# A change to a kernel

A Trainium2 kernel in Tile for eight cores. Each change is traced through the code before it is run; then its result is given, and at the end why.

## The inputs

From the reference program:

~~~python
kernel_name = 'mk_xattn_ffn_d1_seqx_r4_7472c3'
~~~

The reference program's inputs, by name, type and shape, before any split over the cores:

~~~text
x: bfloat16 [64, 128, 512]
ctx_2048: bfloat16 [64, 128, 512]
L0_xattn_Wq: bfloat16 [512, 2048]
L0_xattn_Wk: bfloat16 [512, 512]
L0_xattn_Wv: bfloat16 [512, 512]
L0_xattn_Wo: bfloat16 [2048, 512]
L0_xattn_q_norm_w: bfloat16 [128]
L0_xattn_k_norm_w: bfloat16 [128]
L0_ffn_gate_w: bfloat16 [12, 512]
L0_ffn_w1: bfloat16 [12, 64, 512]
L0_ffn_w2: bfloat16 [12, 512, 64]
L0_ffn_w3: bfloat16 [12, 64, 512]
~~~

## The kernel

This version passes the check below. Lines that stand in the diff are not repeated here, as marked.

~~~python
import concourse.bass as bass
import concourse.tile as tile
from concourse import mybir
from concourse.libnrt import PhysicalAddress, get_dma_mask_from_physical, logical_to_physical_core_id
BF = mybir.dt.bfloat16
F32 = mybir.dt.float32
HF = mybir.dt.float16
U32 = mybir.dt.uint32
ACT = mybir.ActivationFunctionType
ALU = mybir.AluOpType
AX = mybir.AxisListType
P = 128
NB = 8
H = 16
G = 4
D = 512
KT_N = 4
E = 12
F = 64
NF = 6
CAP = 854
GROUPS = [list(range(8))]
POOL = mybir.EngineType.Pool
SP = mybir.EngineType.SP
def input_shard_spec():
    dp = (("core_a", "core_b", "hbm"), None, None)
    return {"x": dp, "ctx_2048": dp}
def kernel(tc, ins, outs):
    nc = tc.nc
    out = outs[0]
    x_d, c_d = ins["x"], ins["ctx_2048"]
    wq_d, wk_d, wv_d, wo_d = (ins["L0_xattn_" + n] for n in ("Wq", "Wk", "Wv", "Wo"))
# ... lines 33 to 39 stand in the diff
            return es.enter_context(tc.tile_pool(name=name, bufs=bufs, **k))
        cst = pool("cst")
        wp = pool("wp")
        big = pool("big")
        tmp = pool("tmp", bufs=2)
        ps = pool("ps", bufs=2, space=bass.MemoryType.PSUM)
        nc.scalar.preload_act_table_set("natural_log_exp_and_others")
        ident = cst.tile([P, P], BF, name="ident")
        identh = cst.tile([P, P], HF, name="identh")
        ones = cst.tile([P, P], BF, name="ones")
        tri = cst.tile([P, P], BF, name="tri")
        nc.vector.memset(ones[:], 1.0)
        nc.gpsimd.affine_select(ident[:], ones[:], pattern=[[-1, P]], compare_op=ALU.is_equal,
                                fill=0.0, base=0, channel_multiplier=1)
        nc.vector.tensor_copy(identh[:], ident[:])
        nc.gpsimd.affine_select(tri[:], ones[:], pattern=[[1, P]], compare_op=ALU.is_gt,
                                fill=0.0, base=0, channel_multiplier=-1)
        esel = cst.tile([P, NF, 2, F], BF, name="esel")
        onesw = cst.tile([P, NF, 2, F], BF, name="onesw")
# ... lines 59 to 107 stand in the diff
            return ps.tile([P, 4, P], dt, name="tr", tag="tr", bufs=2)
        def rsqrt(dst, src, scale, eps):
            n = src.shape[-1]
# ... lines 111 to 130 stand in the diff
                nc.scalar.activation(junk[:], kp[:, g * P:(g + 1) * P], ACT.Square, accum_out=ssk[:, g:g + 1])
            rk = tmp.tile([P, G], F32, name="rk", tag="rk")
            rsqrt(rk[:], ssk[:], 1.0 / P, eps6)
# ... lines 134 to 154 stand in the diff
                layernorm(xn[:], xb[:, b, :])
                xp = tr_ps()
# ... lines 157 to 232 stand in the diff
            xn = tmp.tile([P, D], HF, name="xn", tag="xn")
# ... lines 234 to 403 stand in the diff
                zero = logical_to_physical_core_id(arm.logical - rank)
                zpa = PhysicalAddress.from_phys(zero)
                mask = get_dma_mask_from_physical(me.phys, zero)
                if rank == 0:
                    cc.wait_entry_barrier(synchronizes=[land[:]])
                    tot_inc = 0
# ... lines 410 to 420 stand in the diff
~~~

## The check

Each version is built for the chip and then run in the instruction-level simulator with its race detector on. The run must end, and the outputs must be finite and agree with the reference within bounds. A version can fail by a data race, a semaphore race, a deadlock, NaN or inf, wrong values, a read of memory that it has not written, or a refusal by the build. The simulator fills memory that was never written with NaN and refuses most reads of bytes that still belong to an earlier tile. Tile gives a tile its slot at its first write; tiles of one tag take their slots in the order in which the code first writes them, while other ready work may be reordered; a deadlock over slots is found when the kernel is built.

## Change 1, to the kernel above

~~~diff
--- before.py
+++ after.py
@@ -33,7 +33,6 @@
     gw_d = ins["L0_ffn_gate_w"]
     w1_d, w2_d, w3_d = (ins["L0_ffn_w%d" % i] for i in (1, 2, 3))
     pid = nc.vector.partition_id()
-    land = nc.dram_tensor("land", [7, NB, P, D], BF, kind="Internal")
     from contextlib import ExitStack
     with ExitStack() as es:
         def pool(name, bufs=1, **k):
@@ -59,49 +58,67 @@
         nc.vector.memset(onesw[:], 1.0)
         nc.gpsimd.affine_select(esel[:], onesw[:], pattern=[[-2, NF], [-1, 2], [0, F]],
                                 compare_op=ALU.is_equal, fill=0.0, base=0, channel_multiplier=1)
-        ones1 = cst.tile([1, P], F32, name="ones1")
-        nc.vector.memset(ones1[:], 1.0)
         iota12 = cst.tile([P, E], F32, name="iota12")
         nc.gpsimd.iota(iota12[:], pattern=[[1, E]], base=0, channel_multiplier=0,
                        allow_small_or_imprecise_dtypes=True)
-        mtab = cst.tile([1, 16], F32, name="mtab")
-        nc.vector.memset(mtab[:], 0.0)
-        nc.vector.memset(mtab[:, 0:8], 1.0)
-        maskr = cst.tile([1, 8], F32, name="maskr")
-        nc.vector.tensor_copy(maskr[:], mtab[:, bass.ds(8 - pid, 8)])
+        onesh = cst.tile([8, P], HF, name="onesh")
+        nc.vector.memset(onesh[:], 1.0)
+        before = cst.tile([8, P], HF, name="before")
+        nc.vector.tensor_copy(before[:], tri[0:8, bass.ds(pid, 1)].broadcast_to([8, P]))
         eps6 = cst.tile([P, 1], F32, name="eps6")
         nc.vector.memset(eps6[:], 1e-6)
         eps5 = cst.tile([P, 1], F32, name="eps5")
         nc.vector.memset(eps5[:], 1e-5)
-        ctxs = []
-        for b in range(NB):
-            ctxs.append(tmp.tile([P, D], BF, name="ctx", tag="ctx", bufs=4))
-        wk = wp.tile([P, KT_N, D], BF, name="wk")
-        wv = wp.tile([P, KT_N, D], BF, name="wv")
+        blob = wp.tile([P, 28672], BF, name="blob", tag="blob")
+        wo = blob[:, 0:8192].rearrange("p (h n) -> p h n", h=H)
+        kT = blob[:, 8192:12288].bitcast(HF).rearrange("p (b g d) -> p b g d", b=NB, g=G)
+        vv = blob[:, 12288:16384].bitcast(HF).rearrange("p (b n) -> p b n", b=NB)
+        wk = blob[:, 16384:18432].rearrange("p (k n) -> p k n", k=KT_N)
+        wv = blob[:, 18432:20480].rearrange("p (k n) -> p k n", k=KT_N)
+        q1 = blob[:, 20480:28672].bitcast(HF).rearrange("p (h t) -> p h t", h=H)
+        q0 = wp.tile([P, H, 512], HF, name="q0", tag="q0")
+        qTs = [q0[:], q1]
+        stg = wp.tile([P, 8192], BF, name="stg", tag="stg")
+        ctx = stg[:, 0:4096].rearrange("p (b n) -> p b n", b=NB)
+        xTs = [stg[:, 4096 + 2048 * i:6144 + 2048 * i].bitcast(HF).rearrange("p (k t) -> p k t", k=KT_N) for i in range(2)]
         wq = wp.tile([P, KT_N, H * P], BF, name="wq", tag="wq")
-        wo = wp.tile([P, H, D], BF, name="wo")
         xb = big.tile([P, NB, D], BF, name="xb")
-        nc.sync.dma_start(ctxs[0][:], c_d[0])
-        nc.sync.dma_start(wk[:], wk_d[:, :].rearrange("(k p) n -> p k n", p=P))
-        nc.sync.dma_start(ctxs[1][:], c_d[1])
-        nc.sync.dma_start(wv[:], wv_d[:, :].rearrange("(k p) n -> p k n", p=P))
-        for b in range(2, 4):
-            nc.sync.dma_start(ctxs[b][:], c_d[b])
-        nc.sync.dma_start(xb[:, 0:4, :], x_d[0:4].rearrange("b s d -> s b d"))
+        def ld_wq(eng, j):
+            eng.dma_start(wq[:, :, j * 512:(j + 1) * 512],
+                          wq_d[:, j * 512:(j + 1) * 512].rearrange("(k p) n -> p k n", p=P))
+        def ld3(eng, dst, src, lo, n):
+            eng.dma_start(dst[:, lo:lo + n, :], src[lo:lo + n].rearrange("b s d -> s b d"))
+        nc.scalar.dma_start(xb[:, 0, :], x_d[0])
+        nc.sync.dma_start(ctx[:, 0, :], c_d[0])
+        nc.sync.dma_start(wk, wk_d[:, :].rearrange("(k p) n -> p k n", p=P))
+        ld3(nc.scalar, xb, x_d, 1, 3)
+        ld_wq(nc.scalar, 0)
+        ld3(nc.sync, ctx, c_d, 1, 3)
+        nc.sync.dma_start(wv, wv_d[:, :].rearrange("(k p) n -> p k n", p=P))
         qw = cst.tile([P, 2], BF, name="qw")
         nc.gpsimd.dma_start(qw[:, 0:1], ins["L0_xattn_q_norm_w"][:].rearrange("(p o) -> p o", o=1))
         nc.gpsimd.dma_start(qw[:, 1:2], ins["L0_xattn_k_norm_w"][:].rearrange("(p o) -> p o", o=1))
-        for j in range(4):
-            nc.sync.dma_start(wq[:, :, j * 512:(j + 1) * 512],
-                              wq_d[:, j * 512:(j + 1) * 512].rearrange("(k p) n -> p k n", p=P))
-        for b in range(4, 8):
-            nc.sync.dma_start(ctxs[b][:], c_d[b])
-        nc.sync.dma_start(xb[:, 4:8, :], x_d[4:8].rearrange("b s d -> s b d"))
-        nc.sync.dma_start(wo[:], wo_d[:, :].rearrange("(h p) n -> p h n", p=P))
+        ld_wq(nc.sync, 1)
+        ld3(nc.sync, ctx, c_d, 4, 4)
+        ld_wq(nc.sync, 2)
+        ld3(nc.sync, xb, x_d, 4, 4)
+        ld_wq(nc.sync, 3)
+        nc.sync.dma_start(wo, wo_d[:, :].rearrange("(h p) n -> p h n", p=P))
         gwn = cst.tile([E, D], BF, name="gwn")
         nc.sync.dma_start(gwn[:], gw_d[:, :])
         wqk = cst.tile([P, 1], F32, name="wqk")
         nc.vector.scalar_tensor_tensor(wqk[:], qw[:, 0:1], P ** -0.5, qw[:, 1:2], ALU.mult, ALU.mult)
+        def load_raw(wd, which):
+            if which == 2:
+                r = tmp.tile([P, KT_N, E, F], BF, name="wraw2", tag="wraw", bufs=2)
+                for k in range(KT_N):
+                    nc.sync.dma_start(r[:, k, :, :], wd[:, k * P:(k + 1) * P, :].rearrange("e p f -> p e f"))
+            else:
+                r = tmp.tile([P, NF, D], BF, name="wraw", tag="wraw", bufs=2)
+                nc.sync.dma_start(r[:], wd[:, :, :].rearrange("e f h -> (e f) h").rearrange("(i p) h -> p i h", p=P))
+            return r
+        r1 = load_raw(w1_d, 1)
+        r3 = load_raw(w3_d, 3)
         def mm_ps():
             return ps.tile([P, 512], F32, name="mm", tag="mm", bufs=2)
         def tr_ps(dt=HF):
@@ -111,20 +128,24 @@
             t = tmp.tile([P, 16], F32, name="rs", tag="rs", bufs=4)
             nc.scalar.activation(t[:, :n], src, ACT.Ln, bias=eps[:], scale=scale)
             nc.scalar.activation(dst, t[:, :n], ACT.Exp, scale=-0.5)
-        kT = big.tile([P, NB, G, P], HF, name="kT")
-        vv = big.tile([P, NB, D], HF, name="vv")
+        def layernorm(dst, src):
+            st = tmp.tile([P, 6], F32, name="st", tag="st")
+            mv = tmp.tile([P, 2], F32, name="mv", tag="mv")
+            nc.vector.bn_stats(st[:], src)
+            nc.vector.bn_aggr(mv[:], st[:])
+            rstd = tmp.tile([P, 1], F32, name="rstd", tag="rstd")
+            rsqrt(rstd[:], mv[:, 1:2], 1.0, eps5)
+            nc.vector.tensor_scalar(dst, src, mv[:, 0:1], rstd[:, 0:1], ALU.subtract, ALU.mult)
         def kv(b):
             cT_p = tr_ps(BF)
             for k in range(KT_N):
-                nc.tensor.transpose(cT_p[:, k, :], ctxs[b][:, k * P:(k + 1) * P], ident[:])
+                nc.tensor.transpose(cT_p[:, k, :], ctx[:, b, k * P:(k + 1) * P], ident[:])
             cT = tmp.tile([P, KT_N, P], BF, name="cT", tag="cT", bufs=2)
             nc.vector.tensor_copy(cT[:], cT_p[:])
+            yield 0.3
             kp = mm_ps()
             for k in range(KT_N):
                 nc.tensor.matmul(kp[:], cT[:, k, :], wk[:, k, :], start=k == 0, stop=k == KT_N - 1)
-            vp = mm_ps()
-            for k in range(KT_N):
-                nc.tensor.matmul(vp[:], cT[:, k, :], wv[:, k, :], start=k == 0, stop=k == KT_N - 1)
             ssk = tmp.tile([P, G], F32, name="ssk", tag="ssk")
             junk = tmp.tile([P, P], BF, name="junk", tag="junk")
             for g in range(G):
@@ -134,21 +155,19 @@
             kn = tmp.tile([P, G, P], HF, name="kn", tag="kn")
             nc.vector.tensor_tensor(kn[:], kp[:].rearrange("p (g d) -> p g d", g=G),
                                     rk[:, :].unsqueeze(2).broadcast_to([P, G, P]), ALU.mult)
+            yield 1.0
+            vp = mm_ps()
+            for k in range(KT_N):
+                nc.tensor.matmul(vp[:], cT[:, k, :], wv[:, k, :], start=k == 0, stop=k == KT_N - 1)
             nc.scalar.copy(vv[:, b, :], vp[:])
+            yield 1.0
             kT_p = tr_ps()
             for g in range(G):
                 nc.tensor.transpose(kT_p[:, g, :], kn[:, g, :], identh[:])
             nc.vector.tensor_scalar(kT[:, b, :, :], kT_p[:], wqk[:, 0:1], None, ALU.mult)
-        def layernorm(dst, src):
-            st = tmp.tile([P, 6], F32, name="st", tag="st")
-            mv = tmp.tile([P, 2], F32, name="mv", tag="mv")
-            nc.vector.bn_stats(st[:], src)
-            nc.vector.bn_aggr(mv[:], st[:])
-            rstd = tmp.tile([P, 1], F32, name="rstd", tag="rstd")
-            rsqrt(rstd[:], mv[:, 1:2], 1.0, eps5)
-            nc.vector.tensor_scalar(dst, src, mv[:, 0:1], rstd[:, 0:1], ALU.subtract, ALU.mult)
+            yield 0.3
         def xnorm(hf):
-            xT = tmp.tile([P, KT_N, 512], HF, name="xT", tag="xT", bufs=2)
+            xT = xTs[hf]
             for j in range(4):
                 b = hf * 4 + j
                 xn = tmp.tile([P, D], HF, name="xn", tag="xn")
@@ -157,76 +176,90 @@
                 for k in range(KT_N):
                     nc.tensor.transpose(xp[:, k, :], xn[:, k * P:(k + 1) * P], identh[:])
                 nc.vector.tensor_copy(xT[:, :, j * P:(j + 1) * P], xp[:])
-            return xT
-        qTs = [tmp.tile([P, H, 512], HF, name="qT", tag="qh") for i in range(2)]
-        ssq = [ps.tile([P, 4, H], F32, name="ssq", tag="sm", bufs=1) for i in range(1)]
-        ssq_sb = [big.tile([P, 4, H], F32, name="ssqs%d" % i) for i in range(2)]
+                yield 0.3
         rqs = [big.tile([P, 4, H], F32, name="rq%d" % i) for i in range(2)]
-        def qhead(hf, xT, h):
-            qp = mm_ps()
-            for k in range(KT_N):
-                nc.tensor.matmul(qp[:], wq[:, k, h * P:(h + 1) * P], xT[:, k, :], start=k == 0, stop=k == KT_N - 1)
-            q = qTs[hf]
-            nc.scalar.copy(q[:, h, :], qp[:])
-            sq = tmp.tile([P, 512], BF, name="sq", tag="sq", bufs=3)
-            nc.gpsimd.tensor_tensor(sq[:], q[:, h, :], q[:, h, :], ALU.mult)
-            sp = ps.tile([P, 4], F32, name="sm", tag="sm", bufs=1)
-            for j in range(4):
-                nc.tensor.matmul(sp[:, j:j + 1], sq[:, j * P:(j + 1) * P], ones[:, 0:1], start=True, stop=True)
-            nc.vector.tensor_copy(ssq_sb[hf][:, :, h], sp[:])
-        def qnorm(hf):
-            t = tmp.tile([P, 4 * H], F32, name="qn", tag="qn")
-            nc.scalar.activation(t[:], ssq_sb[hf][:].rearrange("p a b -> p (a b)"), ACT.Ln, bias=eps6[:], scale=1.0 / P)
-            nc.scalar.activation(rqs[hf][:].rearrange("p a b -> p (a b)"), t[:], ACT.Exp, scale=-0.5)
-        def attn(b):
+        def qgroup(hf, g):
+            q, xT = qTs[hf], xTs[hf]
+            sqs = []
+            sp = None
+            for i in range(5):
+                if i < 4:
+                    h = 4 * g + i
+                    qp = mm_ps()
+                    for k in range(KT_N):
+                        nc.tensor.matmul(qp[:], wq[:, k, h * P:(h + 1) * P], xT[:, k, :], start=k == 0, stop=k == KT_N - 1)
+                    nc.scalar.copy(q[:, h, :], qp[:])
+                    sq = tmp.tile([P, 512], BF, name="sq", tag="sq", bufs=3)
+                    nc.gpsimd.tensor_tensor(sq[:], q[:, h, :], q[:, h, :], ALU.mult)
+                    sqs.append(sq)
+                if i:
+                    if sp is None:
+                        sp = ps.tile([P, 4, 4], F32, name="ssq", tag="sm", bufs=1)
+                    for j in range(4):
+                        nc.tensor.matmul(sp[:, j, i - 1:i], sqs[i - 1][:, j * P:(j + 1) * P], ones[:, 0:1],
+                                         start=True, stop=True)
+                yield 1.1 if i < 4 else 0.2
+            t = tmp.tile([P, 4, 4], F32, name="qn", tag="qn")
+            nc.scalar.activation(t[:], sp[:], ACT.Ln, bias=eps6[:], scale=1.0 / P)
+            nc.scalar.activation(rqs[hf][:, :, 4 * g:4 * g + 4], t[:], ACT.Exp, scale=-0.5)
+        def score(b, g):
             hf, j = divmod(b, 4)
             q, rq = qTs[hf], rqs[hf]
-            oT = tmp.tile([P, H, P], HF, name="oT", tag="oT", bufs=2)
-            for g in range(G):
-                sp = ps.tile([P, 4, P], F32, name="sc", tag="sc", bufs=2)
-                for i in range(4):
-                    nc.tensor.matmul(sp[:, i, :], q[:, g * 4 + i, j * P:(j + 1) * P], kT[:, b, g, :],
-                                     start=True, stop=True)
-                mx = tmp.tile([P, 4], F32, name="mx", tag="mx", bufs=3)
-                nc.vector.tensor_reduce(mx[:], sp[:], AX.X, ALU.max)
-                nb = tmp.tile([P, 4], F32, name="nb", tag="nb", bufs=3)
-                nc.vector.scalar_tensor_tensor(nb[:], mx[:], -1.0, rq[:, j, g * 4:g * 4 + 4], ALU.mult, ALU.mult)
-                pr = tmp.tile([P, 4, P], HF, name="pr", tag="pr", bufs=3)
-                sm = tmp.tile([P, 4], F32, name="sme", tag="sme", bufs=3)
-                for i in range(4):
-                    nc.scalar.activation(pr[:, i, :], sp[:, i, :], ACT.Exp, bias=nb[:, i:i + 1],
-                                         scale=rq[:, j, g * 4 + i:g * 4 + i + 1], accum_out=sm[:, i:i + 1])
-                rs = tmp.tile([P, 4], F32, name="rsm", tag="rsm", bufs=3)
-                nc.vector.reciprocal(rs[:], sm[:])
-                pn = tmp.tile([P, 4, P], HF, name="pn", tag="pn", bufs=3)
-                nc.gpsimd.tensor_tensor(pn[:], pr[:], rs[:, :].unsqueeze(2).broadcast_to([P, 4, P]), ALU.mult)
-                pp = tr_ps()
-                for i in range(4):
-                    nc.tensor.transpose(pp[:, i, :], pn[:, i, :], identh[:])
-                pT = tmp.tile([P, 4, P], HF, name="pT", tag="pT", bufs=3)
-                nc.vector.tensor_copy(pT[:], pp[:])
-                op = ps.tile([P, 512], F32, name="op", tag="op", bufs=1)
-                nc.tensor.matmul(op[:], vv[:, b, g * P:(g + 1) * P], pT[:].rearrange("p a b -> p (a b)"),
+            sp = ps.tile([P, 4, P], F32, name="sc", tag="sc", bufs=2)
+            for i in range(4):
+                nc.tensor.matmul(sp[:, i, :], q[:, g * 4 + i, j * P:(j + 1) * P], kT[:, b, g, :],
                                  start=True, stop=True)
-                nc.vector.tensor_copy(oT[:, g * 4:(g + 1) * 4, :].rearrange("p a b -> p (a b)"), op[:])
-            return oT
-        x1 = big.tile([P, NB, D], F32, name="x1")
-        xn2T = big.tile([P, KT_N, NB * P], HF, name="xn2T")
-        gwT = cst.tile([P, KT_N, E], BF, name="gwT")
+            mx = tmp.tile([P, 4], F32, name="mx", tag="mx", bufs=4)
+            nc.vector.tensor_reduce(mx[:], sp[:], AX.X, ALU.max)
+            nb = tmp.tile([P, 4], F32, name="nb", tag="nb", bufs=4)
+            nc.vector.scalar_tensor_tensor(nb[:], mx[:], -1.0, rq[:, j, g * 4:g * 4 + 4], ALU.mult, ALU.mult)
+            pr = tmp.tile([P, 4, P], HF, name="pr", tag="pr", bufs=3)
+            sm = tmp.tile([P, 4], F32, name="sme", tag="sme", bufs=4)
+            for i in range(4):
+                nc.scalar.activation(pr[:, i, :], sp[:, i, :], ACT.Exp, bias=nb[:, i:i + 1],
+                                     scale=rq[:, j, g * 4 + i:g * 4 + i + 1], accum_out=sm[:, i:i + 1])
+            return pr, sm
+        def normp(pr, sm):
+            rs = tmp.tile([P, 4], F32, name="rsm", tag="rsm", bufs=4)
+            nc.vector.reciprocal(rs[:], sm[:])
+            pn = tmp.tile([P, 4, P], HF, name="pn", tag="pn", bufs=3)
+            nc.gpsimd.tensor_tensor(pn[:], pr[:], rs[:, :].unsqueeze(2).broadcast_to([P, 4, P]), ALU.mult)
+            return pn
+        def transp(pn):
+            pp = tr_ps()
+            for i in range(4):
+                nc.tensor.transpose(pp[:, i, :], pn[:, i, :], identh[:])
+            pT = tmp.tile([P, 4, P], HF, name="pT", tag="pT", bufs=2)
+            nc.vector.tensor_copy(pT[:], pp[:])
+            return pT
+        def pv(b, g, pT, oT):
+            op = ps.tile([P, 512], F32, name="op", tag="op", bufs=1)
+            nc.tensor.matmul(op[:], vv[:, b, g * P:(g + 1) * P], pT[:].rearrange("p a b -> p (a b)"),
+                             start=True, stop=True)
+            nc.vector.tensor_copy(oT[:, g * 4:(g + 1) * 4, :].rearrange("p a b -> p (a b)"), op[:])
         logit = big.tile([P, NB, E], F32, name="logit")
         Msel = big.tile([P, NB, 2, E], BF, name="Msel")
         rw = big.tile([P, NB, 2], F32, name="rw")
         Srun = big.tile([P, NB + 1, 2 * E], BF, name="Srun")
         nc.vector.memset(Srun[:, 0, :], 0.0)
+        gpad = big.tile([P, NB, P], BF, name="gpad")
+        nc.gpsimd.memset(gpad[:], 0.0)
+        gwT = cst.tile([P, KT_N, E], BF, name="gwT")
         def gate_T():
             gp = tr_ps(BF)
             for k in range(KT_N):
                 nc.tensor.transpose(gp[:, k, 0:E], gwn[:, k * P:(k + 1) * P], ident[0:E, 0:E])
             nc.vector.tensor_copy(gwT[:], gp[:, :, 0:E])
+            yield 0.2
+        if8 = big.tile([P, NB, 2], F32, name="if8")
+        m8 = big.tile([P, NB, 8], F32, name="m8")
+        i8 = big.tile([P, NB, 8], U32, name="i8")
         def wo_ln(b, oT):
             wp_ = mm_ps()
             for h in range(H):
                 nc.tensor.matmul(wp_[:], oT[:, h, :], wo[:, h, :], start=h == 0, stop=h == H - 1)
+                if h % 4 == 3 and h < 15:
+                    yield 1.05
             nc.vector.tensor_tensor(x1[:, b, :], wp_[:], xb[:, b, :], ALU.add)
             xf = tmp.tile([P, D], F32, name="xf", tag="xf")
             layernorm(xf[:], x1[:, b, :])
@@ -234,170 +267,247 @@
             nc.scalar.copy(xn[:], xf[:])
             xl = tmp.tile([P, D], HF, name="xl", tag="xl")
             nc.gpsimd.tensor_tensor(xl[:], xf[:], xn[:], ALU.subtract)
+            yield 1.05
+            yield 0
             xp = tr_ps()
             for k in range(KT_N):
                 nc.tensor.transpose(xp[:, k, :], xn[:, k * P:(k + 1) * P], identh[:])
             nc.vector.tensor_copy(xn2T[:, :, b * P:(b + 1) * P], xp[:])
+            yield 0.3
             xp = tr_ps()
             for k in range(KT_N):
                 nc.tensor.transpose(xp[:, k, :], xl[:, k * P:(k + 1) * P], identh[:])
-            xlT = tmp.tile([P, KT_N, P], HF, name="xlT", tag="pT", bufs=3)
-            nc.vector.tensor_copy(xlT[:], xp[:])
-            lp = ps.tile([P, E], F32, name="sm", tag="sm", bufs=1)
+            xlT = tmp.tile([P, KT_N, P], HF, name="xlT", tag="xlT", bufs=2)
+            nc.scalar.copy(xlT[:], xp[:])
+            yield 0.3
+            lp = ps.tile([P, E], F32, name="lg", tag="op", bufs=1)
             for k in range(KT_N):
                 nc.tensor.matmul(lp[:], xn2T[:, k, b * P:(b + 1) * P], gwT[:, k, :], start=k == 0, stop=False)
             for k in range(KT_N):
                 nc.tensor.matmul(lp[:], xlT[:, k, :], gwT[:, k, :], start=False, stop=k == KT_N - 1)
             lg = logit[:, b, :]
             nc.vector.tensor_copy(lg, lp[:])
-            m8 = tmp.tile([P, 8], F32, name="m8", tag="m8")
-            i8 = tmp.tile([P, 8], U32, name="i8", tag="i8")
-            nc.vector.max(m8[:], lg)
-            nc.vector.max_index(i8[:], m8[:], lg)
-            if8 = tmp.tile([P, 2], F32, name="if8", tag="if8")
-            nc.vector.tensor_copy(if8[:], i8[:, 0:2])
-            for s in range(2):
-                nc.vector.tensor_scalar(Msel[:, b, s, :], iota12[:], if8[:, s:s + 1], None, ALU.is_equal)
-            d = tmp.tile([P, 1], F32, name="dl", tag="dl")
-            nc.vector.tensor_tensor(d[:], m8[:, 1:2], m8[:, 0:1], ALU.subtract)
-            e = tmp.tile([P, 2], F32, name="el", tag="el")
-            nc.scalar.activation(e[:, 0:1], d[:], ACT.Exp)
-            nc.vector.tensor_scalar(e[:, 1:2], e[:, 0:1], 1.0, None, ALU.add)
-            nc.vector.reciprocal(rw[:, b, 0:1], e[:, 1:2])
-            nc.vector.tensor_tensor(rw[:, b, 1:2], rw[:, b, 0:1], e[:, 0:1], ALU.mult)
-            nc.vector.tensor_tensor(Srun[:, b + 1, :], Srun[:, b, :], Msel[:, b, :, :].rearrange("p s e -> p (s e)"), ALU.add)
+            nc.vector.max(m8[:, b, :], lg)
+            nc.vector.max_index(i8[:, b, :], m8[:, b, :], lg)
+            yield 0.2
+        def route(b0, n):
+            s = slice(b0, b0 + n)
+            nc.vector.tensor_copy(if8[:, s, :], i8[:, s, 0:2])
+            nc.vector.tensor_tensor(Msel[:, s].rearrange("p b s e -> p (b s) e"),
+                                    iota12[:].unsqueeze(1).broadcast_to([P, 2 * n, E]),
+                                    if8[:, s, :].rearrange("p b s -> p (b s)").unsqueeze(2).broadcast_to([P, 2 * n, E]),
+                                    ALU.is_equal)
+            for b in range(b0, b0 + n):
+                nc.vector.tensor_tensor(Srun[:, b + 1, :], Srun[:, b, :], Msel[:, b].rearrange("p s e -> p (s e)"), ALU.add)
+        def route_w(b0, n):
+            s = slice(b0, b0 + n)
+            d = tmp.tile([P, NB, 2], F32, name="dl", tag="dl")
+            nc.vector.tensor_tensor(d[:, 0:n, 0], m8[:, s, 1], m8[:, s, 0], ALU.subtract)
+            nc.scalar.activation(d[:, 0:n, 1], d[:, 0:n, 0], ACT.Exp)
+            nc.vector.tensor_scalar(d[:, 0:n, 0], d[:, 0:n, 1], 1.0, None, ALU.add)
+            nc.vector.reciprocal(rw[:, s, 0], d[:, 0:n, 0])
+            nc.vector.tensor_tensor(rw[:, s, 1], rw[:, s, 0], d[:, 0:n, 1], ALU.mult)
         w2T = big.tile([P, NF, D], BF, name="w2T")
-        def load_raw(wd, which):
-            if which == 2:
-                r = tmp.tile([P, KT_N, E, F], BF, name="wraw2", tag="wraw", bufs=2)
-                for k in range(KT_N):
-                    nc.sync.dma_start(r[:, k, :, :], wd[:, k * P:(k + 1) * P, :].rearrange("e p f -> p e f"))
-            else:
-                r = tmp.tile([P, NF, D], BF, name="wraw", tag="wraw", bufs=2)
-                nc.sync.dma_start(r[:], wd[:, :, :].rearrange("e f h -> (e f) h").rearrange("(i p) h -> p i h", p=P))
-            return r
         def ffn_w13(r, wT):
             for i in range(NF):
                 tp = tr_ps(BF)
                 for k in range(KT_N):
                     nc.tensor.transpose(tp[:, k, :], r[:, i, k * P:(k + 1) * P], ident[:])
-                nc.any.tensor_copy(wT[:, :, i * P:(i + 1) * P], tp[:])
+                nc.scalar.copy(wT[:, :, i * P:(i + 1) * P], tp[:])
+                yield 0.3
         def ffn_w2(r):
             for i in range(NF):
                 tp = tr_ps(BF)
                 for k in range(KT_N):
                     nc.tensor.transpose(tp[:, k, :], r[:, k, 2 * i:2 * i + 2, :].rearrange("p e f -> p (e f)"), ident[:])
-                nc.any.tensor_copy(w2T[:, i, :], tp[:].rearrange("p a b -> p (a b)"))
-        for b in range(4):
-            kv(b)
-        xT0 = xnorm(0)
-        for h in range(H):
-            qhead(0, xT0, h)
-        qnorm(0)
-        r1 = load_raw(w1_d, 1)
-        r3 = load_raw(w3_d, 3)
-        for b in range(4, 8):
-            kv(b)
-        xT1 = xnorm(1)
-        gate_T()
-        oTs = {}
-        for b in range(4):
-            oTs[b] = attn(b)
-            for h in range(4 * b, 4 * b + 4):
-                qhead(1, xT1, h)
-            if b:
-                wo_ln(b - 1, oTs.pop(b - 1))
-        qnorm(1)
-        for b in range(4, 8):
-            oTs[b] = attn(b)
-            wo_ln(b - 1, oTs.pop(b - 1))
-            if b == 4:
-                w13T = wp.tile([P, 2, KT_N, NF * P], BF, name="w13T", tag="wq")
-                w1T, w3T = w13T[:, 0], w13T[:, 1]
-                ffn_w13(r1, w1T)
-                ffn_w13(r3, w3T)
-                r2 = load_raw(w2_d, 2)
-            if b == 6:
-                ffn_w2(r2)
-        wo_ln(7, oTs.pop(7))
-        cp = ps.tile([P, 2 * E], F32, name="sm", tag="sm", bufs=1)
-        nc.tensor.matmul(cp[:], ones[:], Srun[:, NB, :], start=True, stop=True)
-        mine = cst.tile([1, 2 * E], F32, name="mine")
-        every = cst.tile([1, 8, 2 * E], F32, name="every")
-        nc.vector.tensor_copy(mine[:], cp[0:1, :])
-        with tc.collective(replica_groups=GROUPS, shared_outs=[every[:]], sems=1) as cc:
-            (recv,) = cc.sems
-            inc = cc.remote_dma_broadcast_einops(every[:], mine[:], remote_sem=recv, repeat="R p f -> S p R f")
-            cc.wait_inc(recv, inc, acquire=[every[:]])
-        pos = big.tile([P, NB, 2 * E], F32, name="pos")
-        pp_ = ps.tile([P, NB, 2 * E], F32, name="sm", tag="sm", bufs=1)
-        for b in range(NB):
-            nc.tensor.matmul(pp_[:, b, :], ones[:], Srun[:, b, :], start=True, stop=False)
-            nc.tensor.matmul(pp_[:, b, :], tri[:], Msel[:, b, :, :].rearrange("p s e -> p (s e)"), start=False, stop=True)
-        nc.vector.tensor_copy(pos[:], pp_[:])
-        hTs = [tmp.tile([P, NF, 512], BF, name="hT", tag="qh") for i in range(2)]
-        def stage1(hf):
+                nc.scalar.copy(w2T[:, i, :], tp[:].rearrange("p a b -> p (a b)"))
+                yield 0.3
+        def stage1(hf, hT, bank):
             for i in range(NF):
-                ap_ = mm_ps()
+                ap_ = bank()
                 for k in range(KT_N):
                     nc.tensor.matmul(ap_[:], w1T[:, k, i * P:(i + 1) * P], xn2T[:, k, hf * 512:(hf + 1) * 512],
                                      start=k == 0, stop=k == KT_N - 1)
                 a = tmp.tile([P, 512], BF, name="a", tag="sq", bufs=3)
                 nc.scalar.copy(a[:], ap_[:])
-                bp = mm_ps()
+                yield 1.05
+                bp = bank()
                 for k in range(KT_N):
                     nc.tensor.matmul(bp[:], w3T[:, k, i * P:(i + 1) * P], xn2T[:, k, hf * 512:(hf + 1) * 512],
                                      start=k == 0, stop=k == KT_N - 1)
-                pr = tmp.tile([P, 512], BF, name="ab", tag="pr", bufs=3)
-                nc.vector.tensor_tensor(pr[:], bp[:], a[:], ALU.mult)
-                nc.scalar.activation(hTs[hf][:, i, :], pr[:], ACT.Silu)
-        stage1(0)
-        msk = cst.tile([1, 8, 2 * E], F32, name="msk")
-        nc.vector.tensor_tensor(msk[:], every[:], maskr[:, :].unsqueeze(2).broadcast_to([1, 8, 2 * E]), ALU.mult)
-        off = cst.tile([1, 2 * E], F32, name="off")
-        nc.vector.tensor_reduce(off[:], msk[:].rearrange("p r e -> p e r"), AX.X, ALU.add)
-        tot = cst.tile([1, E], F32, name="tot")
-        nc.vector.tensor_reduce(tot[:], every[:, :, 0:E].rearrange("p r e -> p e r"), AX.X, ALU.add)
-        nc.vector.tensor_tensor(off[:, E:], off[:, E:], tot[:], ALU.add)
-        offp = ps.tile([P, 2 * E], F32, name="sm", tag="sm", bufs=1)
-        nc.tensor.matmul(offp[:], ones1[:], off[:], start=True, stop=True)
-        offb = cst.tile([P, 2 * E], F32, name="offb")
-        nc.vector.tensor_copy(offb[:], offp[:])
-        nc.vector.tensor_tensor(pos[:], pos[:], offb[:, :].unsqueeze(1).broadcast_to([P, NB, 2 * E]), ALU.add)
-        keep = big.tile([P, NB, 2 * E], F32, name="keep")
-        nc.vector.scalar_tensor_tensor(keep[:].rearrange("p b e -> p (b e)"), pos[:].rearrange("p b e -> p (b e)"), float(CAP),
-                                       Msel[:].rearrange("p b s e -> p (b s e)"), ALU.is_lt, ALU.mult)
-        k4 = keep[:].rearrange("p b (s e) -> p b s e", s=2)
-        nc.vector.tensor_tensor(k4, k4, rw[:].unsqueeze(3).broadcast_to([P, NB, 2, E]), ALU.mult)
-        gpad = big.tile([P, NB, P], BF, name="gpad")
-        nc.vector.memset(gpad[:], 0.0)
-        nc.vector.tensor_tensor(gpad[:, :, 0:E], k4[:, :, 0, :], k4[:, :, 1, :], ALU.add)
+                nc.vector.tensor_tensor(hT[:, i, :], bp[:], a[:], ALU.mult)
+                yield 1.05
+        class Filler:
+            def __init__(self, width):
+                self.queue, self.live, self.width, self.done, self.rr, self.debt = [], [], width, set(), 0, 0.0
+            def add(self, name, gen, front=False):
+                self.queue.insert(0 if front else len(self.queue), (name, gen))
+            def step(self):
+                while len(self.live) < self.width and self.queue:
+                    self.live.append(self.queue.pop(0))
+                if not self.live:
+                    return None
+                self.rr %= len(self.live)
+                name, gen = self.live[self.rr]
+                try:
+                    c = next(gen)
+                    self.rr += 1
+                    return c
+                except StopIteration:
+                    self.live.pop(self.rr)
+                    self.done.add(name)
+                    return 0.0
+            def spend(self, us):
+                self.debt += us
+                while self.debt > 0:
+                    c = self.step()
+                    if c is None:
+                        self.debt = 0
+                        return
+                    self.debt -= c
+            def need(self, *names):
+                while not all(n in self.done for n in names):
+                    assert self.step() is not None, names
+            def drain(self):
+                while self.step() is not None:
+                    pass
+        fl = Filler(3)
+        fl.add("x0", xnorm(0))
+        fl.add("k0", kv(0))
+        fl.add("k1", kv(1))
+        fl.add("q00", qgroup(0, 0))
+        fl.add("k2", kv(2))
+        fl.add("k3", kv(3))
+        fl.need("x0", "k0", "k1", "q00")
+        for n, g in (("q01", qgroup(0, 1)), ("k4", kv(4)), ("q02", qgroup(0, 2)), ("x1", xnorm(1)), ("q03", qgroup(0, 3)),
+                     ("k5", kv(5)), ("q10", qgroup(1, 0)), ("k6", kv(6)), ("q11", qgroup(1, 1)), ("k7", kv(7)),
+                     ("q12", qgroup(1, 2)), ("gw", gate_T()), ("q13", qgroup(1, 3))):
+            fl.add(n, g)
+        oTs = {}
+        pend = []
+        def slot(item, us):
+            pend.append([item, None])
+            if item is not None:
+                pend[-1][1] = score(*item)
+            fl.spend(us * 0.35)
+            if len(pend) > 1 and pend[-2][0] is not None:
+                pend[-2][1] = normp(*pend[-2][1])
+            if len(pend) > 3 and pend[-4][0] is not None:
+                b, g = pend[-4][0]
+                pv(b, g, pend[-4][1], oTs[b])
+                if g == G - 1:
+                    done_attn(b)
+            fl.spend(us * 0.35)
+            if len(pend) > 2 and pend[-3][0] is not None:
+                pend[-3][1] = transp(pend[-3][1])
+            fl.spend(us * 0.3)
+        def done_attn(b):
+            if b >= 4:
+                fl.add("o%d" % b, wo_ln(b, oTs[b]), front=True)
+        for g in range(G):
+            fl.need("q0%d" % g)
+            for j in range(4):
+                fl.need("k%d" % j)
+                if g == 0:
+                    oTs[j] = tmp.tile([P, H, P], HF, name="oT", tag="oT", bufs=4)
+                slot((j, g), 2.7)
+        fl.drain()
+        x1 = wp.tile([P, NB, D], F32, name="x1", tag="stg")
+        w13T = wp.tile([P, 2, KT_N, NF * P], BF, name="w13T", tag="wq")
+        w1T, w3T = w13T[:, 0], w13T[:, 1]
+        xn2T = None
+        def start_second():
+            for n, g_ in (("o0", wo_ln(0, oTs[0])), ("w1", ffn_w13(r1, w1T)), ("o1", wo_ln(1, oTs[1])),
+                          ("w3", ffn_w13(r3, w3T)), ("o2", wo_ln(2, oTs[2])), ("o3", wo_ln(3, oTs[3]))):
+                fl.add(n, g_)
+        n = 0
+        hTs = [None, None]
+        for b in range(4, 8):
+            for g in range(G):
+                if n == 3:
+                    xn2T = wp.tile([P, KT_N, NB * P], HF, name="xn2T", tag="q0")
+                    start_second()
+                if n == 4:
+                    fl.need("o0")
+                if g == 0:
+                    oTs[b] = tmp.tile([P, H, P], HF, name="oT", tag="oT", bufs=4)
+                slot((b, g), 3.3)
+                if n == 9:
+                    fl.need("w1")
+                    r2 = load_raw(w2_d, 2)
+                    fl.need("w3", "o3")
+                    route(0, 4)
+                    hTs[0] = tmp.tile([P, NF, 512], BF, name="hT", tag="wraw", bufs=2)
+                    fl.add("s0", stage1(0, hTs[0], mm_ps))
+                    fl.add("w2", ffn_w2(r2))
+                n += 1
+        for i in range(3):
+            slot(None, 1.0)
+        fl.drain()
+        route(4, 4)
+        cp = ps.tile([P, 2 * E], F32, name="cp", tag="sm", bufs=1)
+        nc.tensor.matmul(cp[:], ones[:], Srun[:, NB, :], start=True, stop=True)
+        mine = cst.tile([1, 2 * E], HF, name="mine")
+        every = cst.tile([8, 2 * E], HF, name="every")
+        nc.vector.tensor_copy(mine[:], cp[0:1, :])
+        with tc.collective(replica_groups=GROUPS, shared_outs=[every[:]], sems=1) as cc:
+            (recv,) = cc.sems
+            inc = cc.remote_dma_broadcast_einops(every[:], mine[:], remote_sem=recv, repeat="R p f -> S (R p) f")
+            cc.wait_inc(recv, inc, acquire=[every[:]])
+        route_w(0, 8)
+        Mrw = big.tile([P, NB, 2, E], F32, name="Mrw")
+        nc.vector.tensor_tensor(Mrw[:].rearrange("p b s e -> p (b s) e"), Msel[:].rearrange("p b s e -> p (b s) e"),
+                                rw[:].rearrange("p b s -> p (b s)").unsqueeze(2).broadcast_to([P, 2 * NB, E]), ALU.mult)
+        pos = ps.tile([P, NB, 2 * E], F32, name="pos", tag="sm", bufs=1)
+        for b in range(NB):
+            nc.tensor.matmul(pos[:, b, :], ones[:], Srun[:, b, :], start=True, stop=False)
+            nc.tensor.matmul(pos[:, b, :], tri[:], Msel[:, b, :, :].rearrange("p s e -> p (s e)"), start=False, stop=False)
+        def sc_ps():
+            return ps.tile([P, 512], F32, name="scw", tag="sc", bufs=2)
+        def silu(hf):
+            for i in range(NF):
+                nc.scalar.activation(hTs[hf][:, i, :], hTs[hf][:, i, :], ACT.Silu)
+        silu(0)
+        hTs[1] = tmp.tile([P, NF, 512], BF, name="hT", tag="wraw", bufs=2)
+        for i, _ in enumerate(stage1(1, hTs[1], mm_ps)):
+            if i % 2:
+                nc.scalar.activation(hTs[1][:, i // 2, :], hTs[1][:, i // 2, :], ACT.Silu)
+        nc.tensor.matmul(pos[:, :, E:], onesh[:], every[:, 0:E].unsqueeze(1).broadcast_to([8, NB, E]), start=False, stop=False)
+        nc.tensor.matmul(pos[:], before[:], every[:].unsqueeze(1).broadcast_to([8, NB, 2 * E]), start=False, stop=True)
+        keep = big.tile([P, NB, 2, E], F32, name="keep")
         gT = big.tile([P, NB, P], BF, name="gT")
         for q4 in range(2):
+            s = slice(q4 * 4, q4 * 4 + 4)
+            nc.vector.scalar_tensor_tensor(keep[:, s].rearrange("p b s e -> p (b s e)"), pos[:, s].rearrange("p b e -> p (b e)"),
+                                           float(CAP), Mrw[:, s].rearrange("p b s e -> p (b s e)"), ALU.is_lt, ALU.mult)
+            nc.vector.tensor_tensor(gpad[:, s, 0:E], keep[:, s, 0, :], keep[:, s, 1, :], ALU.add)
             tp = tr_ps(BF)
             for j in range(4):
                 nc.tensor.transpose(tp[:, j, :], gpad[:, q4 * 4 + j, :], ident[:])
-            nc.vector.tensor_copy(gT[:, q4 * 4:q4 * 4 + 4, :], tp[:])
-        def stage2(hf):
-            for i in range(NF):
-                gp = mm_ps()
-                nc.tensor.matmul(gp[:], esel[:, i, :, :].rearrange("p a f -> p (a f)"),
-                                 gT[:, hf * 4:hf * 4 + 4, :].rearrange("p a b -> p (a b)"), start=True, stop=True)
-                nc.vector.tensor_tensor(hTs[hf][:, i, :], gp[:], hTs[hf][:, i, :], ALU.mult)
+            nc.vector.tensor_copy(gT[:, s, :], tp[:])
+        def stage2(hf, i):
+            gp = sc_ps()
+            nc.tensor.matmul(gp[:], esel[:, i, :, :].rearrange("p a f -> p (a f)"),
+                             gT[:, hf * 4:hf * 4 + 4, :].rearrange("p a b -> p (a b)"), start=True, stop=True)
+            nc.vector.tensor_tensor(hTs[hf][:, i, :], gp[:], hTs[hf][:, i, :], ALU.mult)
         def stage3(b):
             hf, j = divmod(b, 4)
             yp = mm_ps()
             for i in range(NF):
                 nc.tensor.matmul(yp[:], hTs[hf][:, i, j * P:(j + 1) * P], w2T[:, i, :], start=i == 0, stop=i == NF - 1)
             nc.vector.tensor_tensor(xb[:, b, :], yp[:], x1[:, b, :], ALU.add)
-        stage2(0)
-        for b in range(4):
-            stage3(b)
-        stage1(1)
-        stage2(1)
+        for i in range(NF):
+            stage2(0, i)
+        for j in range(4):
+            stage3(j)
+            for i in range(2):
+                if 2 * j + i < NF:
+                    stage2(1, 2 * j + i)
         for b in range(4, 8):
             stage3(b)
-        with tc.collective(replica_groups=GROUPS, shared_outs=[land[:]], sems=NB) as cc:
+        land = wp.tile([P, 7, NB, D], BF, name="land", tag="blob")
+        PIECES = [(0, 1), (1, 1), (2, 2), (4, 2), (6, 2)]
+        with tc.collective(replica_groups=GROUPS, shared_outs=[land[:]], sems=len(PIECES)) as cc:
             for arm in tc.SwitchCoreId([POOL, SP], n=128):
                 rank = arm.logical % 8
                 me = arm.pa
@@ -410,11 +520,13 @@
                     for r in range(1, 8):
                         src = logical_to_physical_core_id(arm.logical + r)
                         tot_inc += bin(get_dma_mask_from_physical(src, zero)).count("1")
-                    for b in range(NB):
-                        nc.sync.dma_start(out[b], xb[:, b, :])
-                        cc.wait_inc(cc.sems[b], tot_inc, acquire=[land[:]])
-                        nc.sync.dma_start(out[8 + b:64:8], land[:, b])
+                    for p, (lo, nb_) in enumerate(PIECES):
+                        nc.sync.dma_start(out[lo:lo + nb_].rearrange("b s d -> s b d"), xb[:, lo:lo + nb_, :])
+                        cc.wait_inc(cc.sems[p], tot_inc, acquire=[land[:, :, lo:lo + nb_, :]])
+                        for r in range(7):
+                            nc.sync.dma_start(out[8 * r + 8 + lo:8 * r + 8 + lo + nb_].rearrange("b s d -> s b d"),
+                                              land[:, r, lo:lo + nb_, :])
                 else:
-                    for b in range(NB):
-                        cc.remote_dma(land[rank - 1, b], xb[:, b, :], remote_sem=cc.sems[b], pid=zpa.pnc,
-                                      routing_id=zpa.rid, dma_engine_mask=mask)
+                    for p, (lo, nb_) in enumerate(PIECES):
+                        cc.remote_dma(land[:, rank - 1, lo:lo + nb_, :], xb[:, lo:lo + nb_, :], remote_sem=cc.sems[p],
+                                      pid=zpa.pnc, routing_id=zpa.rid, dma_engine_mask=mask)
~~~

### Trace

1. The diff in order.
- `land` moves from DRAM to an SBUF tile on tag "blob".
- Setup: `ones1`, `mtab` and `maskr` go; `onesh` and `before` ([8, 128] HF) arrive. `blob` (28672 BF), `q0` and `stg` carry views for wo, kT, vv, wk, wv, q1, ctx and xTs. Loads split over sync and scalar; `r1`, `r3` load early.
- `kv` and `xnorm` become generators. `qhead` becomes `qgroup` (tags "mm", "sq" bufs=3, "sm" bufs=1). `attn` splits into score/normp/transp/pv.
- `wo_ln` yields; its logits move to tag "op"; routing is batched.
- `Filler(3)` interleaves the generators; `slot` pipelines attention. x1, w13T, xn2T, hT reuse "stg", "wq", "q0", "wraw".
- Tail: offsets by matmul into `pos`; five output pieces.

2. Space. Tag `wp`: 57344 (blob) + 16384 (q0) + 16384 (stg) + 16384 (wq) = 106496 bytes. `big` is about 22 KiB, `tmp` about 55 KiB with oT at 16 KiB and wraw at 12 KiB, `cst` a few KiB. The sum is near 187 KiB, well below the roughly 208 KiB usable the Trainium skill gives. PSUM: mm 2, tr 2, sm 1, sc 2, op 1, exactly 8 banks.

3. Initial filler. Does q00 read xT before x0 writes it? Live is x0, k0, k1. After four yields each, x0 stops on its fifth step, and only then does `self.live.append(self.queue.pop(0))` bring in q00. k2 and k3 follow. q00 runs its six steps alone among the qgroups, so its "sm" tile and its "sq" tiles have no rival. `fl.need("x0", "k0", "k1", "q00")` ends with live empty. In order.

4. Second queue: q01, k4, q02, x1, q03 and so on. Width 3 makes live = [q01, k4, q02], so two qgroups run at once. Call their squares A0..A3 (q01) and B0..B3 (q02). Spending by hand, `slot((0,0), 2.7)`:
- +0.945: q01 i=0 writes A0, cost 1.1, debt -0.155.
- +0.945 = 0.79: k4 takes 0.3, then q02 i=0 writes B0, debt -0.61.
- +0.81 = 0.20: q01 i=1 writes A1, allocates q01's `sp`, reads A0; debt -0.90.

Slot (1,0): +0.945 = 0.045: k4, 1.0, debt -0.955. +0.945 = -0.01, nothing. +0.81 = 0.80: q02 i=1 writes B1, then its `sp` is first written by matmuls that read B0; debt -0.30.

Slot (2,0): 0.645: q01 i=2 writes A2, reads A1; debt -0.455. Then 0.49: k4, debt -0.51. Then 0.30: q02 i=2 writes B2, reads B1; debt -0.80.

Slot (3,0): 0.145: q01 i=3 writes A3, reads A2.

The first writes on tag "sq" are thus A0, B0, A1, B1, A2, B2, A3.

5. Can those run with `tag="sq", bufs=3` and `sp = ps.tile([P, 4, 4], F32, name="ssq", tag="sm", bufs=1)`?
- q01's `sp` owns the only "sm" slot from q01's i=1. Its last reader is `nc.scalar.activation(t[:], sp[:], ACT.Ln, ...)`, which needs all four columns, hence the matmuls reading A3.
- q02's `sp` cannot be written until that Ln is done. So every matmul that reads B0, B1 or B2 waits, and none of those squares can be released.
- "sq" slots: A0, B0, A1 fill the three. A0 is read and its slot goes to B1. A1 is read and its slot goes to A2. Now B0, B1, A2.
- A2 is read by q01's own matmuls (not blocked) and its slot goes to B2, which comes before A3 in the tag's order. Now B0, B1, B2.
- A3 is next and needs a slot. B0 is freed only by q02's `sp` matmul, which waits for q01's `sp`, which waits for Ln, which waits for A3.

That is a closed ring: A3 -> "sq" slot of B0..B2 -> "sm" slot -> Ln of q01 -> A3.

6. Could reordering of ready work break the ring? The write of A3 may not pass B2 on the same tag, since tiles of one tag are first written in code order. q02's `sp` likewise follows q01's. If B2 is delayed, A3 is delayed behind it. No member can become ready by moving other work, so the ring holds on every schedule.

7. Does any `need` finish q01 before q02 starts? In the loop `fl.need("q0%d" % g)` for g=0 names q00, already done, and `fl.need("k%d" % j)` names k0..k3, done in the same early phase: when q00 reached its sixth step, k2 and k3 had stopped in round five. `fl.need("q01")` comes only at g=1, and steps q01, k4 and q02 in rotation anyway. Nothing separates the two.

8. Remaining places, briefly.
- oT4 is first written by `pv(4,0)` at n=3, before all reads of oT0 are traced. Those remaining wo matmuls need only `wp_`, wo and oT0, so they can run ahead and free the slot. No ring there.
- wo_ln(0) starts at n=3. Item 15's pv falls in the slot n=2, so oTs[0..3] are complete.
- x1 on "stg" and w13T on "wq" come after `fl.drain()`, which ends all ctx, xT and wq readers. xn2T on "q0" comes after the sixteenth `score`.
- "wraw" order r1, r3, r2, hT0, hT1: `need("w1")` precedes r2, `need("w3","o3")` precedes hT0, and a drain precedes hT1.
- `land` needs 7 x 8 x 512 = 28672 elements, the size of blob, whose readers all come earlier in the code.

9. Weighing. The operands of the new matmuls (`onesh` and `every`, both HF on 8 partitions) and the sizes raise no refusal in the printed lines. The ring over "sq" and "sm" between q01 and q02 is certain on every schedule and would be met while the kernel is being built, before any simulated instruction. The forecast is a deadlock over slots.

Verdict before the run: it deadlocks (chance of passing: 4 in 100).

### Result

The version deadlocked.

~~~text
concourse.bass_interp.DeadlockException: Deadlock detected!
Tile wraw2_2109 (needed by I-2110, InstDMACopy from kernel.py::115) is waiting for a slot of tag 'wraw' of pool 'tmp' (bufs=2); all of that tag's slots are held by wraw_159, wraw_161.
Tile ssq_534 (needed by I-535, InstMatmult from kernel.py::199) is waiting for a slot of tag 'sm' of pool 'ps' (bufs=1); all of that tag's slots are held by ssq_484.
Tile sq_618 (needed by I-619, InstTensorTensor from kernel.py::193) is waiting for a slot of tag 'sq' (without tag= or offset=, a tile's tag is its name) of pool 'tmp' (bufs=3); all of that tag's slots are held by sq_474, sq_532, sq_590.
Tile sc_849 (needed by I-850, InstMatmult from kernel.py::210) is waiting for a slot of tag 'sc' (without tag= or offset=, a tile's tag is its name) of pool 'ps' (bufs=2); all of that tag's slots are held by sc_683, sc_775.
If the tiles on a line above must be live at the same time, raise bufs= for their tag or give some of them another tag.
Core 0, ins I-536, InstMatmult from kernel.py::199 deadlocked waiting for instruction I-535, InstMatmult from kernel.py::199 to start in instruction I-536
Core 0, ins I-537, InstMatmult from kernel.py::199 deadlocked waiting for instruction I-535, InstMatmult from kernel.py::199 to start in instruction I-537
Core 0, ins I-592, InstMatmult from kernel.py::199 deadlocked waiting for instruction I-537, InstMatmult from kernels/tile_own_9
~~~

## Why change 1 failed

Another version passed the same check. Against the failing version (the hunks that bear on the fault; 3 others are left out):

~~~diff
--- before.py
+++ after.py
@@ -338,25 +338,20 @@
                 nc.vector.tensor_tensor(hT[:, i, :], bp[:], a[:], ALU.mult)
                 yield 1.05
         class Filler:
-            def __init__(self, width):
-                self.queue, self.live, self.width, self.done, self.rr, self.debt = [], [], width, set(), 0, 0.0
-            def add(self, name, gen, front=False):
-                self.queue.insert(0 if front else len(self.queue), (name, gen))
+            def __init__(self):
+                self.lanes, self.done, self.rr, self.debt = [[], []], set(), 0, 0.0
+            def add(self, lane, name, gen):
+                self.lanes[lane].append((name, gen))
             def step(self):
-                while len(self.live) < self.width and self.queue:
-                    self.live.append(self.queue.pop(0))
-                if not self.live:
-                    return None
-                self.rr %= len(self.live)
-                name, gen = self.live[self.rr]
-                try:
-                    c = next(gen)
-                    self.rr += 1
-                    return c
-                except StopIteration:
-                    self.live.pop(self.rr)
-                    self.done.add(name)
-                    return 0.0
+                for _ in range(2):
+                    self.rr ^= 1
+                    lane = self.lanes[self.rr]
+                    while lane:
+                        try:
+                            return next(lane[0][1])
+                        except StopIteration:
+                            self.done.add(lane.pop(0)[0])
+                return None
             def spend(self, us):
                 self.debt += us
                 while self.debt > 0:
@@ -367,22 +362,23 @@
                     self.debt -= c
             def need(self, *names):
                 while not all(n in self.done for n in names):
-                    assert self.step() is not None, names
+                    assert self.step() is not None or all(n in self.done for n in names), names
             def drain(self):
                 while self.step() is not None:
                     pass
-        fl = Filler(3)
-        fl.add("x0", xnorm(0))
-        fl.add("k0", kv(0))
-        fl.add("k1", kv(1))
-        fl.add("q00", qgroup(0, 0))
-        fl.add("k2", kv(2))
-        fl.add("k3", kv(3))
+        fl = Filler()
+        fl.add(0, "x0", xnorm(0))
+        fl.add(0, "q00", qgroup(0, 0))
+        for b in range(4):
+            fl.add(1, "k%d" % b, kv(b))
         fl.need("x0", "k0", "k1", "q00")
-        for n, g in (("q01", qgroup(0, 1)), ("k4", kv(4)), ("q02", qgroup(0, 2)), ("x1", xnorm(1)), ("q03", qgroup(0, 3)),
-                     ("k5", kv(5)), ("q10", qgroup(1, 0)), ("k6", kv(6)), ("q11", qgroup(1, 1)), ("k7", kv(7)),
-                     ("q12", qgroup(1, 2)), ("gw", gate_T()), ("q13", qgroup(1, 3))):
-            fl.add(n, g)
+        for g in range(1, 4):
+            fl.add(0, "q0%d" % g, qgroup(0, g))
+        fl.add(1, "k4", kv(4))
+        fl.add(1, "x1", xnorm(1))
+        for b in range(5, 8):
+            fl.add(1, "k%d" % b, kv(b))
+        fl.add(1, "gw", gate_T())
         oTs = {}
         pend = []
         def slot(item, us):
@@ -403,9 +399,13 @@
             fl.spend(us * 0.3)
         def done_attn(b):
             if b >= 4:
-                fl.add("o%d" % b, wo_ln(b, oTs[b]), front=True)
+                fl.add(0, "o%d" % b, wo_ln(b, oTs[b]))
         for g in range(G):
             fl.need("q0%d" % g)
+            if g == 3:
+                fl.need("x1")
+                for gg in range(4):
+                    fl.add(0, "q1%d" % gg, qgroup(1, gg))
             for j in range(4):
                 fl.need("k%d" % j)
                 if g == 0:
~~~

The rule comes from the slot rule given under "The check" and from the message: tiles of one tag are first written in code order, and a tile waits while all of its tag's slots are held. A slot is freed only after its tile's last access, here the last reader.

`Filler(3)` makes `q01`, `k4` and `q02` live together, so two `qgroup`s interleave over `tag="sq", bufs=3` and `tag="sm", bufs=1`. `q01`'s `ssq` holds the only "sm" slot until its `ACT.Ln`, which needs the fourth head's square. `q02`'s `ssq` waits for that slot, so none of `q02`'s first three squares can be read or freed. They come before `q01`'s fourth square in the tag's order and fill all three slots.

The message fits: `sq_618` waits on `sq_474`, `sq_532` and `sq_590`, and `ssq_534` waits on `ssq_484`. That these belong to `q02` and `q01` in this way is likely, from the order of the ids. The `wraw` and `sc` lines are likely downstream.

The old kernel had the same `bufs`, but `qhead` calls ran one after another and each `nc.vector.tensor_copy(ssq_sb[hf][:, :, h], sp[:])` freed the bank.

The repair's `self.lanes` with `return next(lane[0][1])` runs one generator per lane, and every `qgroup` is added to lane 0, so no two are ever open together. This removes the ring.

On a chip. The build stops while the instructions are being ordered, so no program exists and nothing reaches a chip.

The trace in hindsight. The forecast was right, and by the real cause. Steps 4 and 5 decided it: the debts recount to first writes A0, B0, A1, B1, A2, B2, A3, and the three held squares are B0, B1, B2, as the message's three `sq` holders suggest. Step 2's "Tag `wp`" is the pool `wp`, which holds four tags, and its byte count stands. The result agrees with step 6: reordering did not open the ring. Step 8's view that `oT`, `stg`, `wq`, `q0` and `wraw` form no ring is untested by this result; the printed hunks of the passing version do not touch those tags, but three hunks are left out. No second fault was named.

To carry over. When code that ran one after another becomes interleaved generators, list the pool tags that two live copies of one generator share, write the tag's first writes in interleaved order, and check that no copy holds a slot the other needs before it can release its own.
